# A change to a kernel

A Trainium2 kernel in Tile. Each change is traced through the code before it is run; then its result is given, and at the end why.

## The inputs

The reference program's inputs, by name, type and shape:

~~~text
L0_attn_a_x: float32 [4, 1024, 256]
L0_attn_a_W_dq: float32 [128, 256]
L0_attn_a_W_uq: float32 [256, 128]
L0_attn_a_W_dkv: float32 [128, 256]
L0_attn_a_W_uk: float32 [256, 128]
L0_attn_a_W_uv: float32 [256, 128]
L0_attn_a_W_o: float32 [256, 256]
L0_attn_b_conv_w: float32 [256, 4]
L0_attn_b_Wq: float32 [256, 128]
L0_attn_b_Wk: float32 [256, 128]
L0_attn_b_Wv: float32 [256, 256]
L0_attn_b_Wb: float32 [256, 4]
L0_attn_b_Wg: float32 [256, 256]
L0_attn_b_norm_w: float32 [64]
L0_attn_b_Wo: float32 [256, 256]
L0_ffn_wf: float32 [256, 256]
L0_ffn_uf: float32 [256, 256]
L0_ffn_bf: float32 [256]
L0_ffn_wi: float32 [256, 256]
L0_ffn_ui: float32 [256, 256]
L0_ffn_bi: float32 [256]
L0_ffn_wc: float32 [256, 256]
L0_ffn_uc: float32 [256, 256]
L0_ffn_bc: float32 [256]
L0_ffn_wo: float32 [256, 256]
L0_ffn_uo: float32 [256, 256]
L0_ffn_bo: float32 [256]
L0_ffn_in_c: float32 [256]
~~~

## The kernel

This version passes the check below. Parts that the changes do not touch are left out, as marked.

~~~python
import math
from contextlib import ExitStack
import concourse.bass as bass
import concourse.tile as tile
from concourse import mybir
from concourse.bass import ds
from concourse.masks import make_identity
from concourse._compat import with_exitstack
F32 = mybir.dt.float32
BF16 = mybir.dt.bfloat16
AF = mybir.ActivationFunctionType
ALU = mybir.AluOpType
AX = mybir.AxisListType
PSUM = bass.MemoryType.PSUM
P = 128
B, T, C = 4, 1024, 256
KC = C // P
TT = 32
NTL = T // TT
EPS = 1e-5
NEG = -1e30
NH, HS = 16, 16
QL = KVL = 128
H, DK, DV = 4, 32, 64
class Ctx:
    pass
def attention(k, w, x):
    nc, tc = k.nc, k.tc
    NT = T // P
    NG = NH // 4
    NU = B * NG
    ROW = HS
    STEPS = [
# ... lines 34 to 37 left out
    with ExitStack() as es:
        wp = es.enter_context(tc.tile_pool(name="a_w", bufs=1))
        big = es.enter_context(tc.tile_pool(name="a_big", bufs=1))
        sm = es.enter_context(tc.tile_pool(name="a_sm", bufs=2))
        dr = es.enter_context(tc.tile_pool(name="a_dram", bufs=2, space=bass.MemoryType.DRAM))
        pys = es.enter_context(tc.tile_pool(name="a_psy", bufs=1, space=PSUM))
        pss = es.enter_context(tc.tile_pool(name="a_pss", bufs=7, space=PSUM))
        batches = [Ctx() for _ in range(B)]
        units = [Ctx() for _ in range(NU)]
        for i, u in enumerate(units):
            u.b, u.g = divmod(i, NG)
        def load(b):
            bt = batches[b]
            bt.xa = big.tile([P, NT, C], F32, tag="xa", name="xa", bufs=3)
            for q in range(2):
                nc.sync.dma_start(
                    out=bt.xa[:, ds(4 * q, 4), :],
                    in_=x[b, ds(q * 512, 512), :].rearrange("(n p) d -> p n d", p=P),
                )
        load(0)
        wdqT = wp.tile([P, KC, QL], F32, name="wdqT")
        wdkvT = wp.tile([P, KC, KVL], F32, name="wdkvT")
        nc.scalar.dma_start(out=wdkvT, in_=w["W_dkvT"].rearrange("(k p) m -> p k m", p=P))
        nc.scalar.dma_start(out=wdqT, in_=w["W_dqT"].rearrange("(k p) m -> p k m", p=P))
        wq = wp.tile([P, C], F32, name="wq")
        wk = wp.tile([P, C], F32, name="wk")
        ve = wp.tile([P, C], F32, name="ve")
        mask = wp.tile([P, 512], F32, name="mask")
# ... lines 66 to 70 left out
        identb = wp.tile([P, P], BF16, name="identb")
        nc.vector.tensor_copy(identb, k.ident)
        mb = wp.tile([P, P], BF16, name="mb")
        nc.gpsimd.memset(mb, 0.0)
# ... lines 75 to 78 left out
        kbuf = [wp.tile([P, T], F32, name=f"k{i}") for i in range(3)]
        qbuf = [wp.tile([P, T], F32, name=f"q{i}") for i in range(3)]
        for i, t in enumerate(kbuf + qbuf):
            (nc.vector if i % 2 else nc.gpsimd).memset(t, 0.0)
        vb = [wp.tile([P, NT, NH, 32], F32, name=f"vb{i}") for i in range(2)]
        for t in vb:
            nc.gpsimd.memset(t, 0.0)
            nc.gpsimd.memset(t[:, :, :, ROW : ROW + 1], 1.0)
        prep = sm.tile([P, 4, 512], F32, tag="p", name="prep", bufs=3).rearrange("p j t -> p (j t)")
# ... lines 88 to 93 left out
        neg = sm.tile([P, 4, 512], F32, tag="p", name="neg", bufs=3).rearrange("p j t -> p (j t)")
# ... lines 95 to 103 left out
        ps = pss.tile([P, KC, P], F32, tag="s", name="ps_wq")
        for kc in range(KC):
            nc.tensor.transpose(ps[:, kc, :], wuq[:, kc, :], k.ident)
        nc.scalar.activation(wq, ps.rearrange("p k m -> p (k m)"), AF.Copy, scale=1.0 / math.sqrt(HS))
        ps = pss.tile([P, KVL], F32, tag="s", name="ps_p1")
        for kc in range(KC):
            nc.tensor.matmul(ps, wuq[:, kc, :], wuk[:, kc, :], start=kc == 0, stop=kc == KC - 1)
        nc.vector.tensor_copy(p1, ps)
        ps = pss.tile([P, C], F32, tag="s", name="ps_ke")
        nc.tensor.matmul(ps, p1, wdq, start=True, stop=True)
        nc.vector.tensor_copy(wk, ps)
        ps = pss.tile([P, C], F32, tag="s", name="ps_ve")
        for kc in range(KC):
            nc.tensor.matmul(ps, wuv[:, kc, :], woT[:, kc, :], start=kc == 0, stop=kc == KC - 1)
        nc.vector.tensor_copy(ve, ps)
        def stats(b, c):
            bt = batches[b]
            st = sm.tile([P, 2, 6], F32, tag="stats", name="stats")
            mv = sm.tile([P, 2, 2], F32, tag="mv", name="mv")
            rs = sm.tile([P, 2], F32, tag="rs", name="rs")
            for i in range(2):
                nc.vector.bn_stats(st[:, i, :], bt.xa[:, c + i, :])
                nc.vector.bn_aggr(mv[:, i, :], st[:, i, :])
            nc.gpsimd.tensor_scalar(rs, mv[:, :, 1], EPS, None, ALU.add)
            nc.gpsimd.tensor_tensor(rs, rs, k.mhalf[:, 0:2], ALU.pow)
            bt.xn = []
            for i in range(2):
                xn = sm.tile([P, C], F32, tag="xn", name="xn")
                nc.gpsimd.tensor_scalar(
                    xn, bt.xa[:, c + i, :], mv[:, i, 0:1], rs[:, i : i + 1], ALU.subtract, ALU.mult
                )
                bt.xn.append(xn)
        def turn(b, c, after=False):
            bt = batches[b]
            if c == 0 and not after:
                bt.xnT = big.tile([P, KC, NT, P], F32, tag="xnT", name="xnT")
            ps = pss.tile([P, KC, 2, P], F32, tag="s", name="ps_ln")
            for i in range(2):
                for kc in range(KC):
                    nc.tensor.transpose(ps[:, kc, i, :], bt.xn[i][:, ds(kc * P, P)], k.ident)
            if after:
                nc.scalar.copy(
                    k.xnT[:, :, b, ds(c * P, 2 * P)], ps.rearrange("p k n t -> p k (n t)")
                )
            else:
                nc.scalar.copy(bt.xnT[:, :, ds(c, 2), :], ps)
        def latent(b, n, name, wt):
            bt = batches[b]
            if n == 0:
                setattr(bt, name, big.tile([P, T], F32, tag=name, name=name))
            ps = pss.tile([P, 512], F32, tag="s", name="ps_lat")
            for kc in range(KC):
                nc.tensor.matmul(
                    ps, wt[:, kc, :], bt.xnT[:, kc, ds(4 * n, 4), :].rearrange("p n t -> p (n t)"),
                    start=kc == 0, stop=kc == KC - 1,
                )
            nc.scalar.copy(getattr(bt, name)[:, ds(n * 512, 512)], ps)
        def vals(b, j):
            bt = batches[b]
            ps = pss.tile([P, 2, C], F32, tag="s", name="ps_v")
            for i in range(2):
                nc.tensor.matmul(ps[:, i, :], bt.ckv[:, ds((j + i) * P, P)], ve, start=True, stop=True)
            nc.scalar.copy(
                vb[b % 2][:, ds(j, 2), :, 0:HS], ps.rearrange("p n (h d) -> p n h d", d=HS)
            )
        def feature(b, mc, n, name, wt, src):
            bt = batches[b]
            if mc == n == 0:
                setattr(bt, name, big.tile([P, KC, T], F32, tag=name, name=name))
            ps = pss.tile([P, 512], F32, tag="s", name="ps_f")
            nc.tensor.matmul(
                ps, wt[:, ds(mc * P, P)], getattr(bt, src)[:, ds(n * 512, 512)], start=True, stop=True
            )
            nc.scalar.copy(getattr(bt, name)[:, mc, ds(n * 512, 512)], ps)
        def heads(i):
            u = units[i]
            bt = batches[u.b]
            u.k, u.q = kbuf[i % 3], qbuf[i % 3]
            if i >= 3:
                nc.sync.dma_start(out=u.q[ds(ROW, 4, step=32), :], in_=u.q[ds(ROW + 1, 4, step=32), :])
            for dst, src in ((u.k, bt.kall), (u.q, bt.qall)):
                for j in range(4):
                    nc.sync.dma_start(
                        out=dst[ds(32 * j, HS), :],
                        in_=src[ds(64 * (u.g % 2) + HS * j, HS), u.g // 2, :],
                    )
        def of_batch(b):
            out = []
            for n in range(2):
                for c in (4 * n, 4 * n + 2):
                    out.append(lambda c=c: stats(b, c))
                    out.append(lambda c=c: turn(b, c))
            for n in range(2):
                out.append(lambda n=n: latent(b, n, "ckv", wdkvT))
                out.append(lambda n=n: latent(b, n, "qd", wdqT))
            for mc in range(KC):
                for n in range(2):
                    out.append(lambda mc=mc, n=n: feature(b, mc, n, "kall", wk, "ckv"))
                    out.append(lambda mc=mc, n=n: feature(b, mc, n, "qall", wq, "qd"))
            for j in range(0, NT, 2):
                out.append(lambda j=j: vals(b, j))
            return out
        def first_cells(g):
            f = k.f
            ps = pss.tile([P, KC], F32, tag="s", name="ps_z0")
            for m in range(KC):
                for kc in range(KC):
                    nc.tensor.matmul(
                        ps[:, m : m + 1], f["u" + g][:, kc, ds(m * P, P)], f["in_c"][:, kc : kc + 1],
                        start=kc == 0, stop=kc == KC - 1,
                    )
            nc.vector.tensor_tensor(f["z" + g], ps, f["b" + g], ALU.add)
        def rows(j):
            return ds(32 * j, 32)
        def quad(i, s):
            first = units[i + 1] if i + 1 < NU else None
            second = units[i] if i >= 0 else None
            qt, c0, n, half, kt = STEPS[s]
            if second is not None:
                p = sm.tile([P, 4, 512], F32, tag="p", name="p", bufs=3)
                second.p[s] = p
                q0 = 512 - n
            if first is not None and s == 0:
                first.m = sm.tile([P, 2, 4, 4], F32, tag="m", name="m")
                first.m0 = sm.tile([P, 4, 4], F32, tag="m0", name="m0")
            kinds = []
            if first is None or second is None:
                kinds.append([(first is not None, j) for j in range(4)])
            else:
                kinds += [[(False, 2), (True, 0), (False, 3), (True, 1)]]
                kinds += [[(False, 0), (True, 2), (False, 1), (True, 3)]]
            def make(kind):
                tiles = []
                diag = kt >= 4 * half
                for one, j in kind:
                    ps = pss.tile([P, 512], F32, tag="s", name="ps_s1" if one else "ps_s2")
                    tiles.append(ps)
                    if diag and not one:
                        nc.tensor.matmul(ps[:, :P], identb, mb, start=True, stop=True)
                for (one, j), ps in zip(kind, tiles):
                    if one:
                        nc.tensor.matmul(
                            ps[:, :n], first.q[rows(j), ds(qt * P, P)], first.k[rows(j), ds(c0, n)],
                            start=True, stop=True,
                        )
                    else:
                        nc.tensor.matmul(
                            ps[:, :n], second.k[rows(j), ds(kt * P, P)],
                            second.q[rows(j), ds(half * 512 + q0, n)], start=not diag, stop=True,
                            skip_group_check=diag,
                        )
                for (one, j), ps in zip(kind, tiles):
                    if not one:
                        nc.scalar.activation(p[:, j, q0:], ps[:, :n], AF.Exp)
                        continue
                    if c0 + n == (qt + 1) * P:
                        junk = sm.tile([P, 512], BF16, tag="junk", name="junk")
                        nc.vector.tensor_tensor_reduce(
                            out=junk[:, :n], in0=ps[:, :n], in1=mask[:, 512 - n :], scale=1.0,
                            scalar=-3e38 if qt < 4 else first.m0[:, j, qt - 4 : qt - 3],
                            op0=ALU.add, op1=ALU.max, accum_out=first.m[:, qt // 4, j, qt % 4 : qt % 4 + 1],
                        )
                    else:
                        nc.vector.tensor_reduce(
                            first.m0[:, j, qt - 4 : qt - 3], ps[:, :n], AX.X, ALU.max
                        )
            make(kinds[0])
# ... lines 271 to 274 left out
        def greatest(i, half):
            u = units[i]
            ps = pss.tile([16, P], F32, tag="s", name="ps_m")
            nc.tensor.transpose(ps, u.m[:, half].rearrange("p j q -> p (j q)"), k.ident)
            mT = sm.tile([16, P], F32, tag="mT", name="mT")
            nc.scalar.copy(mT, ps)
            d = dr.tile([16, P], F32, tag="md", name="md")
            nc.sync.dma_start(out=d, in_=mT)
            nc.sync.dma_start(
                out=u.q[ds(ROW, 4, step=32), ds(half * 512, 512)],
                in_=d.rearrange("(j q) t -> j (q t)", j=4),
            )
        def values(i, s):
# ... lines 288 to 291 left out
            if kt == 0:
                u.y = pys.tile([P, 512], F32, tag="y", name="ps_y")
# ... lines 294 to 298 left out
            if last:
                u.ys = sm.tile([P, 512], F32, tag="ys", name="ys")
                nc.scalar.copy(u.ys, u.y)
        def weighed(i, half):
            u = units[i]
            xa = batches[u.b].xa
            pt = pss.tile([P, 4, 4, 32], F32, tag="s", name="ps_yT")
            for n in range(4):
                nc.tensor.transpose(
                    pt[:, n].rearrange("p j r -> p (j r)"), u.ys[:, ds(n * P, P)], k.ident
                )
            rec = sm.tile([P, 4, 4], F32, tag="rec", name="rec")
            nc.vector.reciprocal(rec, pt[:, :, :, ROW])
            yt = sm.tile([P, 4, 4, HS], F32, tag="yt", name="yt")
# ... lines 313 to 316 left out
            nc.gpsimd.tensor_tensor(xs, xs, yt.rearrange("p n j d -> p n (j d)"), ALU.add)
            if u.g == NG - 1:
                nc.sync.dma_start(
                    out=k.x1[u.b, ds(512 * half, 512), :].rearrange("(n p) d -> p n d", p=P),
                    in_=xa[:, ds(4 * half, 4), :],
                )
        LAG = 2
        with tc.manual_schedule():
# ... lines 325 to 327 left out
            for b in range(1, 3):
                load(b)
            heads(0)
            heads(1)
            rest = now[16:]
            for i in range(-1, NU):
                if i >= 0 and i % NG == 0 and i // NG + 1 < B:
                    rest += of_batch(i // NG + 1)
                if i > NG and i % NG == 1:
                    for c in range(0, NT, 2):
                        rest.append(lambda b=i // NG - 1, c=c: stats(b, c))
                        rest.append(lambda b=i // NG - 1, c=c: turn(b, c, True))
                if i == NG + 1:
                    rest += [lambda g=g: first_cells(g) for g in "fic"]
                left = NG - 1 - i % NG if i >= 0 else 1
                share = -(-len(rest) // left) if left > 0 else len(rest)
                places = [[] for _ in range(24)]
                for a, f in enumerate(rest[:share]):
                    places[2 + a * 21 // max(share, 1)].append(f)
                rest = rest[share:]
                if i + 1 < NU:
                    places[10].append(lambda i=i: greatest(i + 1, 0))
                if 0 <= i < NU - 2:
                    places[18 if i % NG == 2 else 4].append(lambda i=i: heads(i + 2))
                if i >= 0:
                    units[i].p = {}
                    places[0].insert(0, lambda i=i: greatest(i, 1))
                    places[13].insert(0, lambda i=i: weighed(i, 0))
                if i >= 1:
                    places[5].insert(0, lambda i=i: weighed(i - 1, 1))
                for s in range(12):
                    run = quad(i, s)
                    next(run)
                    for f in places[2 * s]:
                        f()
                    at = i * 12 + s - LAG
                    if at >= 0:
                        values(*divmod(at, 12))
# ... lines 366 to 368 left out
                if i == 1:
                    k.load_ffn()
                if i == NG + 2:
                    load(B - 1)
            for at in range(NU * 12 - LAG, NU * 12):
                values(*divmod(at, 12))
            weighed(NU - 1, 1)
def feed_and_delta(k, w, out):
    nc, tc, f = k.nc, k.tc, k.f
    GT = 8
    SUB = 7
    LAG = GT + SUB + 3
    W = TT + 1
    with ExitStack() as es:
        wp = es.enter_context(tc.tile_pool(name="d_w", bufs=1))
        hp = es.enter_context(tc.tile_pool(name="d_h", bufs=6))
        big = es.enter_context(tc.tile_pool(name="d_big", bufs=1))
        sm = es.enter_context(tc.tile_pool(name="d_sm", bufs=1))
        kp = es.enter_context(tc.tile_pool(name="d_keep", bufs=LAG))
        io = es.enter_context(tc.tile_pool(name="d_io", bufs=2))
        dr = es.enter_context(tc.tile_pool(name="d_dram", bufs=2, space=bass.MemoryType.DRAM))
        pps = es.enter_context(tc.tile_pool(name="d_ps", bufs=2, space=PSUM))
        pzu = es.enter_context(tc.tile_pool(name="d_psz", bufs=1, space=PSUM))
        poo = es.enter_context(tc.tile_pool(name="d_pso", bufs=1, space=PSUM))
        pq = es.enter_context(tc.tile_pool(name="d_ps4", bufs=1, space=PSUM))
        wa = wp.tile([P, KC, 2 * P + H], F32, name="wa")
        wv = wp.tile([P, KC, C], F32, name="wv")
        wg = wp.tile([P, KC, C], F32, name="wg")
        wo = wp.tile([P, KC, C], F32, name="wo")
        cw = wp.tile([P, KC, 4], F32, name="cw")
        normw = wp.tile([P, 1], F32, name="normw")
# ... lines 400 to 407 left out
        half = wp.tile([P, H], F32, name="half")
        nc.gpsimd.memset(half, 0.5)
        mp = wp.tile([P, B, TT], F32, name="mp")
# ... lines 411 to 419 left out
        inv = [wp.tile([P, H, P], F32, name=f"inv{i}") for i in range(3)]
        for t in inv:
            nc.gpsimd.memset(t, 0.0)
        sbd = wp.tile([P, B, C], F32, name="sbd")
        nc.gpsimd.memset(sbd, 0.0)
        hist = wp.tile([P, KC, B, 3], F32, name="hist")
        nc.gpsimd.memset(hist, 0.0)
        BT = 4
        BL = BT * TT
        blocks = [Ctx() for _ in range(NTL // BT)]
        tiles = [Ctx() for _ in range(NTL)]
        groups = [Ctx() for _ in range(NTL // GT)]
        def enter(n):
            bl = blocks[n]
            bl.x = io.tile([P, BT, C], F32, tag="xb", name="xb", bufs=1)
            for b in range(B):
                nc.sync.dma_start(
                    out=bl.x[ds(b * TT, TT)],
                    in_=k.x2[b, ds(n * BL, BL), :].rearrange("(c t) d -> t c d", t=TT),
                )
        def stats(o, i):
            st = sm.tile([P, 2, 6], F32, tag="stats", name="stats")
            o.mv = sm.tile([P, 2, 2], F32, tag="mv", name="mv", bufs=2)
            for j in range(2):
                nc.vector.bn_stats(st[:, j, :], o.x[:, 2 * i + j, :])
                nc.vector.bn_aggr(o.mv[:, j, :], st[:, j, :])
        def spread(o):
            rs = o.rs = sm.tile([P, 2, 2], F32, tag="rs", name="rs")
            nc.gpsimd.tensor_scalar(rs[:, :, 0], o.mv[:, :, 1], EPS, None, ALU.add)
            nc.gpsimd.tensor_tensor(rs[:, :, 0], rs[:, :, 0], k.mhalf[:, 0:2], ALU.pow)
            nc.gpsimd.tensor_tensor(rs[:, :, 1], o.mv[:, :, 0], rs[:, :, 0], ALU.mult)
            nc.gpsimd.tensor_scalar(rs[:, :, 1], rs[:, :, 1], -1.0, None, ALU.mult)
        def norm(o, i):
            o.xn = []
            for j in range(2):
                xn = sm.tile([P, C], F32, tag="xn", name="xn", bufs=2)
                nc.scalar.activation(
                    xn, o.x[:, 2 * i + j, :], AF.Identity, bias=o.rs[:, j, 1:2], scale=o.rs[:, j, 0:1]
                )
                o.xn.append(xn)
        def padded(n):
            bl = blocks[n]
            bl.xp = big.tile([P, KC, B, 3 + BL], F32, tag="xp", name="xp")
            nc.gpsimd.tensor_copy(bl.xp[:, :, :, 0:3], hist)
        def norm_T(n, i):
            bl = blocks[n]
            ps = pps.tile([P, KC, B, 2, TT], F32, tag="ps1", name="ps_ln")
            for j in range(2):
                for kc in range(KC):
                    nc.tensor.transpose(ps[:, kc, :, j, :], bl.xn[j][:, ds(kc * P, P)], k.ident)
            nc.scalar.copy(
                bl.xp[:, :, :, ds(3 + 2 * i * TT, 2 * TT)], ps.rearrange("p k b c t -> p k b (c t)")
            )
            if i == 1:
                nc.gpsimd.tensor_copy(hist, bl.xp[:, :, :, BL:])
        def tap(n, kc):
            bl = blocks[n]
            if kc == 0:
                bl.h = hp.tile([P, KC, BT, B, TT], F32, tag="h", name="h")
            if kc == 0:
                bl.ch = []
            bl.ch.append(sm.tile([P, B, BL], F32, tag="ch", name="ch", bufs=2))
            nc.scalar.activation(bl.ch[kc], bl.xp[:, kc, :, 0:BL], AF.Copy, scale=cw[:, kc, 0:1])
        def conv(n, kc):
            bl = blocks[n]
            for i in range(1, 4):
                nc.vector.scalar_tensor_tensor(
                    bl.ch[kc], bl.xp[:, kc, :, ds(i, BL)], cw[:, kc, i : i + 1], bl.ch[kc], ALU.mult, ALU.add
                )
        def silu(n, kc):
            bl = blocks[n]
            nc.scalar.activation(
                bl.h[:, kc].rearrange("p c b t -> p b c t"),
                bl.ch[kc].rearrange("p b (c t) -> p b c t", t=TT), AF.Silu,
            )
        def hT(c, kc):
            return blocks[c // BT].h[:, kc, c % BT].rearrange("p b t -> p (b t)")
        def project(dst, c, wt):
            for kc in range(KC):
                nc.tensor.matmul(dst, hT(c, kc), wt[:, kc, :], start=kc == 0, stop=kc == KC - 1)
        def keys(c):
            r = tiles[c]
            pa = pps.tile([P, 2 * P + H], F32, tag="ps1", name="ps_kq")
            project(pa, c, wa)
            r.k = kp.tile([P, P], F32, tag="k", name="k", bufs=LAG + 1)
            r.q = sm.tile([P, P + H], F32, tag="q", name="q", bufs=2)
            nc.scalar.copy(r.k, pa[:, 0:P])
            nc.scalar.copy(r.q, pa[:, P:])
            r.sq = sm.tile([P, 2 * H, DK], F32, tag="sq", name="sq")
            sq = r.sq.rearrange("p h d -> p (h d)")
            nc.scalar.activation(sq[:, 0:P], r.k, AF.Square)
            nc.scalar.activation(sq[:, P:], r.q[:, 0:P], AF.Square)
        def lengths(c):
            r = tiles[c]
            rn = sm.tile([P, 2 * H], F32, tag="rn", name="rn")
# ... lines 515 to 522 left out
            r.nq = kp.tile([P, H], F32, tag="nq", name="nq", bufs=LAG + 1)
            nc.gpsimd.tensor_scalar(r.nq, rn[:, H:], EPS, None, ALU.mult)
        def vals(c):
            r = tiles[c]
            pv = pps.tile([P, C], F32, tag="ps1", name="ps_v")
            project(pv, c, wv)
            r.v = sm.tile([P, C], F32, tag="v", name="v", bufs=2)
            nc.scalar.copy(r.v, pv)
        def turn(c):
            r = tiles[c]
            pt = pps.tile([P, 2, P], F32, tag="ps1", name="ps_T")
            nc.tensor.transpose(pt[:, 0, :], r.k, k.ident)
            nc.tensor.transpose(pt[:, 1, :], r.q[:, 0:P], k.ident)
            r.kv = kp.tile([P, 4 * P], F32, tag="kv", name="kv")
            r.T = r.kv[:, 0 : 2 * P].rearrange("p (a t) -> p a t", a=2)
            nc.scalar.copy(r.T, pt)
        def products(c):
            r, g = tiles[c], groups[c // GT]
            ps = pq.tile([P, H, 512], F32, tag="ps4", name="ps_a")
# ... lines 542 to 544 left out
            if c % GT == 0:
                g.a = dr.tile([GT, B, H, TT, W], F32, tag="ad", name="ad")
            at = sm.tile([P, H, B, W], F32, tag="at", name="at")
# ... lines 548 to 557 left out
        def scores(t):
            r = tiles[t]
            ps = pq.tile([P, H, 512], F32, tag="ps4", name="ps_p")
            for h in range(H):
                rows = ds(DK * h, DK)
                nc.tensor.matmul(ps[:, h, 0:P], r.T[rows, 0, :], r.T[rows, 1, :], start=True, stop=True)
            r.pm = sm.tile([P, H, P], F32, tag="pm", name="pm")
            nc.vector.tensor_tensor(
                r.pm, ps[:, :, 0:P],
                mp.rearrange("p b t -> p (b t)").unsqueeze(1).broadcast_to([P, H, P]), ALU.mult,
            )
        def fetch(g):
            g.m = big.tile([P, TT, W], F32, tag="m", name="m")
            nc.sync.dma_start(out=g.m, in_=g.a.rearrange("c b h j i -> (c b h) j i"))
        def substitution(g):
            m = g.m
            g.c = sm.tile([P, 2, TT], F32, tag="gc", name="gc")
# ... lines 575 to 584 left out
            def finish(c0, n):
                cols = m[:, :, ds(c0, n)]
                nc.gpsimd.tensor_tensor(
                    cols, cols, g.c[:, 0].unsqueeze(2).broadcast_to([P, TT, n]), ALU.mult
                )
                nc.gpsimd.affine_select(
                    out=cols, in_=cols, compare_op=ALU.is_ge, fill=0.0, base=c0,
                    pattern=[[-1, TT], [1, n]], channel_multiplier=0,
                )
                nc.gpsimd.tensor_copy(diag[:, ds(c0, n)], g.c[:, 0, ds(c0, n)])
            for j in range(1, TT - 1):
                n = TT - 1 - j
                t = sm.tile([P, 256], F32, tag="mt", name="mt", bufs=2)
# ... lines 598 to 609 left out
            g.d = dr.tile([GT, B, H, TT, TT], F32, tag="md", name="md")
            nc.sync.dma_start(out=g.d.rearrange("c b h j i -> (c b h) j i"), in_=m[:, :, 0:TT])
            yield 0
        TOTAL = 1400 + sum(2 * j * (TT - 1 - j) + 200 for j in range(1, TT - 1))
        def substitute(s, share):
            g, i = divmod(s - GT - 2, GT)
            if s < GT + 2 or i >= SUB or g >= len(groups):
                return
            g = groups[g]
            if i == 0 and not hasattr(g, "run"):
                g.run, g.done = substitution(g), 0
            want = TOTAL * (i + share) / SUB
            while g.done < want - 100 or (i == SUB - 1 and share == 1):
                n = next(g.run, None)
                if n is None:
                    break
                g.done += n
        def place(c):
            r, g = tiles[c], groups[c // GT]
            r.inv = inv[c % len(inv)]
            for b in range(B):
                nc.sync.dma_start(
                    out=r.inv[ds(b * TT, TT), :, ds(b * TT, TT)],
                    in_=g.d[c % GT, b].rearrange("h j i -> j h i"),
                )
        def from_state(t):
            r = tiles[t]
            r.po = poo.tile([P, C], F32, tag="o", name="ps_o")
            r.z = r.kv[:, 2 * P :]
            if t == 0:
                return
            pz = pzu.tile([P, C], F32, tag="zu", name="ps_z")
            for a, dst in ((0, pz), (1, r.po)):
                for b in range(B):
                    cols = ds(b * TT, TT)
                    nc.tensor.matmul(
                        dst[cols, :], r.T[:, a, cols], sbd[:, b, :], start=True, stop=a == 0,
                        skip_group_check=a == 1,
                    )
                if a == 0:
                    z = sm.tile([P, C], F32, tag="z", name="z")
                    nc.vector.tensor_tensor(z, r.z, pz, ALU.subtract)
                    r.z = z
        def solve(t):
            r = tiles[t]
            pu = pzu.tile([P, C], F32, tag="zu", name="ps_u")
            for h in range(H):
                cols = ds(h * DV, DV)
                nc.tensor.matmul(pu[:, cols], r.inv[:, h, :], r.z[:, cols], start=True, stop=True)
            r.u = sm.tile([P, C], F32, tag="u", name="u")
            nc.scalar.copy(r.u, pu)
        def state(t):
            r = tiles[t]
            if t == NTL - 1:
                return
            pd = pq.tile([P, B, 512], F32, tag="ps4", name="ps_d")
            for b in range(B):
                rows = ds(b * TT, TT)
                nc.tensor.matmul(pd[:, b, 0:C], r.k[rows, :], r.u[rows, :], start=True, stop=True)
            for h in range(H):
                rows, cols = ds(DK * h, DK), ds(DV * h, DV)
# ... lines 671 to 673 left out
        def gate(t):
            r = tiles[t]
            pg = pps.tile([P, C], F32, tag="ps1", name="ps_g")
            project(pg, t, wg)
            r.gs = sm.tile([P, C], F32, tag="gs", name="gs", bufs=2)
            nc.scalar.activation(r.gs, pg, AF.Silu)
        def within(t):
            r = tiles[t]
            for h in range(H):
                cols = ds(h * DV, DV)
                nc.tensor.matmul(
                    r.po[:, cols], r.pm[:, h, :], r.u[:, cols], start=t == 0, stop=True,
                    skip_group_check=True,
                )
            r.osq = sm.tile([P, H, DV], F32, tag="osq", name="osq")
            nc.scalar.activation(r.osq.rearrange("p h d -> p (h d)"), r.po, AF.Square)
        def scale(t):
            r = tiles[t]
            r.og = sm.tile([P, H, DV], F32, tag="og", name="og", bufs=2)
            nc.vector.tensor_tensor(r.og.rearrange("p h d -> p (h d)"), r.po, r.gs, ALU.mult)
            ms = sm.tile([P, H], F32, tag="ms", name="ms")
            nc.vector.tensor_reduce(ms, r.osq, AX.X, ALU.add)
            nc.gpsimd.tensor_scalar(ms, ms, 1.0 / DV, None, ALU.mult)
            nc.gpsimd.tensor_tensor(ms, ms, r.nq, ALU.add)
            nc.gpsimd.tensor_tensor(ms, ms, k.mhalf[:, 0:H], ALU.pow)
            nc.gpsimd.tensor_tensor(r.og, r.og, ms.unsqueeze(2).broadcast_to([P, H, DV]), ALU.mult)
        def turn_out(t):
            r = tiles[t]
            pt = pps.tile([P, KC, P], F32, tag="ps1", name="ps_oT")
            for kc in range(KC):
                nc.tensor.transpose(pt[:, kc, :], r.og[:, ds(2 * kc, 2), :], k.ident)
            r.oT = sm.tile([P, KC, P], F32, tag="oT", name="oT")
            nc.scalar.copy(r.oT, pt)
        def regain(n):
            bl = blocks[n]
            bl.r = io.tile([P, BT, C], F32, tag="xr", name="xr")
            for b in range(B):
                nc.sync.dma_start(
                    out=bl.r[ds(b * TT, TT)],
                    in_=k.x2[b, ds(n * BL, BL), :].rearrange("(c t) d -> t c d", t=TT),
                )
        def result(t):
            r, bl = tiles[t], blocks[t // BT]
            pf = pps.tile([P, C], F32, tag="ps1", name="ps_f")
            for kc in range(KC):
                nc.tensor.matmul(pf, r.oT[:, kc, :], wo[:, kc, :], start=kc == 0, stop=kc == KC - 1)
            y = sm.tile([P, C], F32, tag="f", name="f", bufs=2)
            nc.scalar.copy(y, pf)
            xs = bl.r[:, t % BT, :]
            nc.gpsimd.tensor_tensor(xs, xs, y, ALU.add)
            if t % BT == BT - 1:
                n = t // BT
                for b in range(B):
                    nc.sync.dma_start(
                        out=k.x3[b, ds(n * BL, BL), :].rearrange("(c t) d -> t c d", t=TT),
                        in_=bl.r[ds(b * TT, TT)],
                    )
        banks = [(pps, "ps1"), (pzu, "zu"), (pps, "ps1"), (poo, "o")]
        state_ = Ctx()
        e = wp.tile([P, NTL // BT, C], F32, name="e")
        def gates(n, t, m):
            if t == m == 0:
                state_.new, state_.bank = [], 0
            if m == 0:
                state_.cur, state_.new = state_.new, []
            cols = ds(n * 512, 512)
            act = []
            for g, fn in (("f", AF.Sigmoid), ("i", AF.Sigmoid), ("c", AF.Tanh)):
                pool, tag = banks[state_.bank % len(banks)]
                state_.bank += 1
                ps = pool.tile([P, 512], F32, tag=tag, name="ps_gate")
                for kc in range(KC):
                    nc.tensor.matmul(
                        ps, f["w" + g][:, kc, ds(m * P, P)], k.xnT[:, kc, t, cols],
                        start=kc == 0, stop=t == 0 and kc == KC - 1,
                    )
                if t > 0:
                    for kc in range(KC):
                        nc.tensor.matmul(
                            ps, f["u" + g][:, kc, ds(m * P, P)], state_.cur[kc],
                            start=False, stop=kc == KC - 1,
                        )
                bias = f[("z" if t == 0 else "b") + g]
                a = kp.tile([P, 512], F32, tag="kv", name="gate")
                nc.scalar.activation(a, ps, fn, bias=bias[:, m : m + 1])
                act.append(a)
            new = kp.tile([P, 512], F32, tag="kv", name="cell")
            nc.gpsimd.tensor_tensor(act[1], act[1], act[2], ALU.mult)
            if t == 0:
                nc.vector.scalar_tensor_tensor(
                    new, act[0], f["in_c"][:, m : m + 1], act[1], ALU.mult, ALU.add
                )
            else:
                nc.vector.tensor_tensor(act[0], act[0], state_.cur[m], ALU.mult)
                nc.vector.tensor_tensor(new, act[0], act[1], ALU.add)
            state_.new.append(new)
        def extra(q, new):
            ps = pps.tile([P, C], F32, tag="ps1", name="ps_e")
            for kc in range(KC):
                nc.tensor.matmul(
                    ps, new[kc][:, ds(q % 4 * P, P)], f["uo"][:, kc, :], start=kc == 0, stop=kc == KC - 1
                )
            nc.vector.tensor_tensor(e[:, q, :], ps, f["bo"], ALU.add)
        posns = [Ctx() for _ in range(NTL // BT)]
        def residual(q, x, name):
            posns[q].x = io.tile([P, B, C], F32, tag="xi", name=name)
            nc.sync.dma_start(out=posns[q].x, in_=x[:, ds(q * P, P), :].rearrange("b p d -> p b d"))
        def fed(q, b, to):
            x = posns[q].x
            ps = pps.tile([P, C], F32, tag="ps1", name="ps_h")
            for kc in range(KC):
                nc.tensor.matmul(
                    ps, k.xnT[:, kc, b, ds(q * P, P)], f["wo"][:, kc, :], start=kc == 0, stop=kc == KC - 1
                )
            h = sm.tile([P, C], F32, tag="hh", name="hh", bufs=2)
            nc.vector.tensor_tensor(h, ps, e[:, q, :], ALU.add)
            nc.scalar.activation(h, h, AF.Tanh)
            nc.gpsimd.tensor_tensor(x[:, b, :], x[:, b, :], h, ALU.add)
            if b == B - 1:
                nc.sync.dma_start(out=to[:, ds(q * P, P), :].rearrange("b p d -> p b d"), in_=x)
        def turned(o, dst):
            ps = pps.tile([P, KC, 2, P], F32, tag="ps1", name="ps_ln")
            for j in range(2):
                for kc in range(KC):
                    nc.tensor.transpose(ps[:, kc, j, :], o.xn[j][:, ds(kc * P, P)], k.ident)
            nc.scalar.copy(dst, ps)
        def woven(groups, shadows):
            done = 0
            for i, g in enumerate(groups):
                g()
                upto = len(shadows) * (i + 1) // len(groups)
                for a in shadows[done:upto]:
                    a()
                done = upto
        def half_gates(n):
            return [lambda t=t, m=m: gates(n, t, m) for t in range(B) for m in range(KC)]
        def last_norms():
            o = Ctx()
            def get(n):
                o.x = io.tile([P, 4, C], F32, tag="xi", name="xl")
                nc.sync.dma_start(
                    out=o.x, in_=k.x1[B - 1, ds(n * 512, 512), :].rearrange("(n p) d -> p n d", p=P)
                )
            parts = []
            for n in range(2):
                parts.append(lambda n=n: get(n))
                for i in range(2):
                    at = n * 512 + i * 2 * P
                    parts.append(lambda i=i: (stats(o, i), spread(o)))
                    parts.append(lambda i=i: norm(o, i))
                    parts.append(lambda at=at: turned(
                        o, k.xnT[:, :, B - 1, ds(at, 2 * P)].rearrange("p k (n t) -> p k n t", n=2)
                    ))
            return parts
        def second_norm(q, i):
            return [
                lambda: stats(posns[q], i), lambda: spread(posns[q]), lambda: norm(posns[q], i),
                lambda: turned(posns[q], k.xnT[:, :, ds(2 * i, 2), ds(q * P, P)]),
            ]
        with tc.manual_schedule():
            NQ = NTL // BT
# ... lines 835 to 837 left out
            AHEAD = 3
            for q in range(AHEAD):
                shadows.append(lambda q=q: residual(q, k.x1, "x1"))
                shadows += [lambda q=q, b=b: fed(q, b, k.x2) for b in range(B)]
                if q == 0:
                    shadows.append(lambda: enter(0))
            for i in range(2):
                shadows.append(lambda i=i: stats(blocks[0], i))
                shadows.append(lambda i=i: (spread(blocks[0]), norm(blocks[0], i)))
                if i == 0:
# ... lines 848 to 853 left out
            for kc in range(KC):
                silu(0, kc)
            new = state_.new
            for q in range(NQ // 2, NQ):
                extra(q, new)
            stats(blocks[1], 0)
            later = {}
            for q in range(NQ):
                for i in range(2):
                    s = max(NTL + 2 * q + i, BT * q + LAG + 6 + i)
                    if s < NTL + LAG + 1:
                        later[s] = (q, i)
            for s in range(NTL + LAG + 1):
                c = s if s < NTL else None
                c1 = s - 1 if 0 <= s - 1 < NTL else None
                t = s - LAG if 0 <= s - LAG < NTL else None
                t1 = s - LAG - 1 if 0 <= s - LAG - 1 < NTL else None
                tn = s - LAG + 1 if 0 <= s - LAG + 1 < NTL else None
                n, i = s // BT + 1, s % BT
                normed = n < len(blocks) and i < 2
                convolved = n < len(blocks) and i >= 2
                q, b = s // BT + AHEAD, s % BT
                feeding = q < NQ
                second = second_norm(*later[s]) if s in later else None
                soon = later.get(s + 1)
                if (s - 1) % GT == 0 and 0 < (s - 1) // GT <= len(groups):
                    fetch(groups[(s - 1) // GT - 1])
                if tn is not None:
                    place(tn)
                if t is not None and t % BT == 0:
                    regain(t // BT)
                if feeding and b == 0:
                    residual(q, k.x1, "x1")
                if soon is not None and soon[1] == 0:
                    residual(soon[0], k.x3, "x3")
                if t is not None:
                    from_state(t)
                    scores(t)
                if normed:
                    spread(blocks[n])
                if second is not None:
                    second[1]()
                if c1 is not None:
                    turn(c1)
                    lengths(c1)
                if convolved:
                    tap(n, i - 2)
                substitute(s, 0.6 if normed else 1)
                if t is not None:
                    solve(t)
                if c is not None:
                    keys(c)
                if t is not None:
                    state(t)
                if t1 is not None:
                    turn_out(t1)
                if normed:
                    if i == 0:
                        padded(n)
                    norm(blocks[n], i)
                if second is not None:
                    second[2]()
                if t is not None:
                    within(t)
                    scale(t)
                if c is not None:
                    vals(c)
                if tn is not None:
                    gate(tn)
                if convolved:
                    conv(n, i - 2)
                if feeding:
                    fed(q, b, k.x2)
                substitute(s, 1)
                if normed and i == 0:
                    stats(blocks[n], 1)
                if c1 is not None:
                    products(c1)
                if t1 is not None:
                    result(t1)
                if normed:
                    norm_T(n, i)
                if normed and i == 1 and n + 1 < len(blocks):
                    enter(n + 1)
                if second is not None:
                    second[3]()
                if soon is not None:
                    second_norm(*soon)[0]()
                if convolved:
                    silu(n, i - 2)
                if i == 3 and n + 1 < len(blocks):
                    stats(blocks[n + 1], 0)
            rest = [(q, i) for q in range(NQ) for i in range(2) if (q, i) not in later.values()]
            shadows = []
            for q, i in rest:
                if i == 0:
                    shadows.append(lambda q=q: residual(q, k.x3, "x3"))
                shadows += second_norm(q, i)
            woven(half_gates(0), shadows)
            new = state_.new
            shadows = [lambda q=q: extra(q, new) for q in range(NQ // 2)]
            for q in range(NQ // 2):
                shadows.append(lambda q=q: residual(q, k.x3, "x3"))
                shadows += [lambda q=q, b=b: fed(q, b, out) for b in range(B)]
            woven(half_gates(1), shadows)
            new = state_.new
            for q in range(NQ // 2, NQ):
                extra(q, new)
            for q in range(NQ // 2, NQ):
                residual(q, k.x3, "x3")
                for b in range(B):
                    fed(q, b, out)
@with_exitstack
def model_kernel(ctx, tc, w, out):
# ... lines 968 to 970 left out
    const = ctx.enter_context(tc.tile_pool(name="const", bufs=1))
    dram = ctx.enter_context(tc.tile_pool(name="dram", bufs=1, space=bass.MemoryType.DRAM))
    k.ident = const.tile([P, P], F32, name="ident")
    make_identity(nc, k.ident)
    k.mhalf = const.tile([P, 8], F32, name="mhalf")
    nc.gpsimd.memset(k.mhalf, -0.5)
    k.xnT = const.tile([P, KC, B, T], F32, name="xnT")
    k.x1, k.x2, k.x3 = (dram.tile([B, T, C], F32, name=f"x{i}") for i in (1, 2, 3))
    f = k.f = {}
    for g in "fico":
        for a in "wu":
            f[a + g] = const.tile([P, KC, C], F32, name=f"ffn_{a}{g}")
    for n in ("bf", "bi", "bc", "in_c", "zf", "zi", "zc"):
        f[n] = const.tile([P, KC], F32, name=f"ffn_{n}")
    f["bo"] = const.tile([P, C], F32, name="ffn_bo")
    def load_ffn():
        for g in "fico":
            for a in "wu":
                nc.sync.dma_start(out=f[a + g], in_=w[f"{a}{g}T"].rearrange("(k p) m -> p k m", p=P))
        for n in ("bf", "bi", "bc", "in_c"):
            nc.sync.dma_start(out=f[n], in_=w[n].rearrange("(k p) -> p k", p=P))
        nc.sync.dma_start(out=f["bo"], in_=w["bo"].partition_broadcast(P))
# ... lines 993 to 995 left out
_INS = [
    ("x", "L0_attn_a_x", False),
    ("W_dq", "L0_attn_a_W_dq", False),
    ("W_dqT", "L0_attn_a_W_dq", True),
    ("W_uq", "L0_attn_a_W_uq", False),
    ("W_dkvT", "L0_attn_a_W_dkv", True),
    ("W_uk", "L0_attn_a_W_uk", False),
    ("W_uv", "L0_attn_a_W_uv", False),
    ("W_oT", "L0_attn_a_W_o", True),
    ("conv_w", "L0_attn_b_conv_w", False),
    ("Wq", "L0_attn_b_Wq", False),
    ("Wk", "L0_attn_b_Wk", False),
    ("Wv", "L0_attn_b_Wv", False),
    ("Wb", "L0_attn_b_Wb", False),
    ("Wg", "L0_attn_b_Wg", False),
    ("norm_w", "L0_attn_b_norm_w", False),
    ("Wo", "L0_attn_b_Wo", False),
    ("wfT", "L0_ffn_wf", True),
    ("ufT", "L0_ffn_uf", True),
    ("bf", "L0_ffn_bf", False),
    ("wiT", "L0_ffn_wi", True),
    ("uiT", "L0_ffn_ui", True),
    ("bi", "L0_ffn_bi", False),
    ("wcT", "L0_ffn_wc", True),
    ("ucT", "L0_ffn_uc", True),
    ("bc", "L0_ffn_bc", False),
    ("woT", "L0_ffn_wo", True),
    ("uoT", "L0_ffn_uo", True),
    ("bo", "L0_ffn_bo", False),
    ("in_c", "L0_ffn_in_c", False),
]
def kernel(**inputs):
# ... lines 1028 to 1031 left out
    from concourse.bass_utils import run_bass_kernel_spmd as _run
    nc = _bacc.Bacc("TRN2", target_bir_lowering=False, num_devices=1)
    arrays, args = {}, {}
    for name, of, transposed in _INS:
        a = _np.asarray(inputs[of])
        a = _np.ascontiguousarray(a.T if transposed else a)
        arrays[f"in_{name}_dram"] = a
        args[name] = nc.dram_tensor(
            f"in_{name}_dram", a.shape, _mybir.dt.from_np(a.dtype), kind="ExternalInput"
        ).ap()
    out = nc.dram_tensor("out_0_dram", (B, T, C), F32, kind="ExternalOutput").ap()
    with _tile.TileContext(nc) as tc:
        model_kernel(tc, args, out)
    r = _run(nc, [arrays], core_ids=[0])
    return r.results[0]["out_0_dram"]
~~~

## The check

Each version is built for the chip and then run in the instruction-level simulator with its race detector on. The run must end, and the outputs must be finite and agree with the reference within bounds. A version can fail by a data race, a semaphore race, a deadlock, NaN or inf, wrong values, a read of memory that it has not written, or a refusal by the build. The simulator fills memory that was never written with NaN and refuses most reads of bytes that still belong to an earlier tile. Tile gives a tile its slot at its first write; tiles of one tag take their slots in the order in which the code first writes them, while other ready work may be reordered; a deadlock over slots is found when the kernel is built.

## Change 1, to the kernel above

~~~diff
--- before.py
+++ after.py
@@ -48,6 +48,7 @@
             u.b, u.g = divmod(i, NG)
         def load(b):
             bt = batches[b]
+            bt.xn = {}
             bt.xa = big.tile([P, NT, C], F32, tag="xa", name="xa", bufs=3)
             for q in range(2):
                 nc.sync.dma_start(
@@ -126,13 +127,13 @@
                 nc.vector.bn_aggr(mv[:, i, :], st[:, i, :])
             nc.gpsimd.tensor_scalar(rs, mv[:, :, 1], EPS, None, ALU.add)
             nc.gpsimd.tensor_tensor(rs, rs, k.mhalf[:, 0:2], ALU.pow)
-            bt.xn = []
+            bt.xn[c] = []
             for i in range(2):
-                xn = sm.tile([P, C], F32, tag="xn", name="xn")
+                xn = sm.tile([P, C], F32, tag="xn", name="xn", bufs=4)
                 nc.gpsimd.tensor_scalar(
                     xn, bt.xa[:, c + i, :], mv[:, i, 0:1], rs[:, i : i + 1], ALU.subtract, ALU.mult
                 )
-                bt.xn.append(xn)
+                bt.xn[c].append(xn)
         def turn(b, c, after=False):
             bt = batches[b]
             if c == 0 and not after:
@@ -140,7 +141,7 @@
             ps = pss.tile([P, KC, 2, P], F32, tag="s", name="ps_ln")
             for i in range(2):
                 for kc in range(KC):
-                    nc.tensor.transpose(ps[:, kc, i, :], bt.xn[i][:, ds(kc * P, P)], k.ident)
+                    nc.tensor.transpose(ps[:, kc, i, :], bt.xn[c][i][:, ds(kc * P, P)], k.ident)
             if after:
                 nc.scalar.copy(
                     k.xnT[:, :, b, ds(c * P, 2 * P)], ps.rearrange("p k n t -> p k (n t)")
@@ -187,12 +188,14 @@
                         out=dst[ds(32 * j, HS), :],
                         in_=src[ds(64 * (u.g % 2) + HS * j, HS), u.g // 2, :],
                     )
+        def normed(b, after=False):
+            out = [lambda c=c: stats(b, c) for c in range(0, NT, 2)]
+            for i, c in enumerate(range(0, NT, 2)):
+                out.insert(min(2 * i + 2, len(out)), lambda c=c: turn(b, c, after))
+            return out
         def of_batch(b):
             out = []
-            for n in range(2):
-                for c in (4 * n, 4 * n + 2):
-                    out.append(lambda c=c: stats(b, c))
-                    out.append(lambda c=c: turn(b, c))
+            out += normed(b)
             for n in range(2):
                 out.append(lambda n=n: latent(b, n, "ckv", wdkvT))
                 out.append(lambda n=n: latent(b, n, "qd", wdqT))
@@ -334,9 +337,12 @@
                 if i >= 0 and i % NG == 0 and i // NG + 1 < B:
                     rest += of_batch(i // NG + 1)
                 if i > NG and i % NG == 1:
-                    for c in range(0, NT, 2):
-                        rest.append(lambda b=i // NG - 1, c=c: stats(b, c))
-                        rest.append(lambda b=i // NG - 1, c=c: turn(b, c, True))
+                    late = normed(i // NG - 1, True)
+                    early = rest[: (len(rest) + 1) // 2] if i // NG + 1 < B else rest
+                    rest = rest[len(early) :]
+                    mixed = [(j / len(late), f) for j, f in enumerate(late)]
+                    mixed += [((j + 0.5) / len(early), f) for j, f in enumerate(early)]
+                    rest = [f for _, f in sorted(mixed, key=lambda a: a[0])] + rest
                 if i == NG + 1:
                     rest += [lambda g=g: first_cells(g) for g in "fic"]
                 left = NG - 1 - i % NG if i >= 0 else 1
@@ -778,9 +784,9 @@
         def residual(q, x, name):
             posns[q].x = io.tile([P, B, C], F32, tag="xi", name=name)
             nc.sync.dma_start(out=posns[q].x, in_=x[:, ds(q * P, P), :].rearrange("b p d -> p b d"))
-        def fed(q, b, to):
+        def fed(q, b, to, bank=(pps, "ps1")):
             x = posns[q].x
-            ps = pps.tile([P, C], F32, tag="ps1", name="ps_h")
+            ps = bank[0].tile([P, C], F32, tag=bank[1], name="ps_h")
             for kc in range(KC):
                 nc.tensor.matmul(
                     ps, k.xnT[:, kc, b, ds(q * P, P)], f["wo"][:, kc, :], start=kc == 0, stop=kc == KC - 1
@@ -860,7 +866,7 @@
             later = {}
             for q in range(NQ):
                 for i in range(2):
-                    s = max(NTL + 2 * q + i, BT * q + LAG + 6 + i)
+                    s = max(NTL + 2 * q + i, BT * q + LAG + 8 + i)
                     if s < NTL + LAG + 1:
                         later[s] = (q, i)
             for s in range(NTL + LAG + 1):
@@ -875,7 +881,7 @@
                 q, b = s // BT + AHEAD, s % BT
                 feeding = q < NQ
                 second = second_norm(*later[s]) if s in later else None
-                soon = later.get(s + 1)
+                soon, early = later.get(s + 1), later.get(s + 3)
                 if (s - 1) % GT == 0 and 0 < (s - 1) // GT <= len(groups):
                     fetch(groups[(s - 1) // GT - 1])
                 if tn is not None:
@@ -884,8 +890,6 @@
                     regain(t // BT)
                 if feeding and b == 0:
                     residual(q, k.x1, "x1")
-                if soon is not None and soon[1] == 0:
-                    residual(soon[0], k.x3, "x3")
                 if t is not None:
                     from_state(t)
                     scores(t)
@@ -913,6 +917,8 @@
                     norm(blocks[n], i)
                 if second is not None:
                     second[2]()
+                if early is not None and early[1] == 0:
+                    residual(early[0], k.x3, "x3")
                 if t is not None:
                     within(t)
                     scale(t)
@@ -920,10 +926,10 @@
                     vals(c)
                 if tn is not None:
                     gate(tn)
+                if feeding:
+                    fed(q, b, k.x2, banks[1 + s % 2 * 2] if s < LAG else banks[0])
                 if convolved:
                     conv(n, i - 2)
-                if feeding:
-                    fed(q, b, k.x2)
                 substitute(s, 1)
                 if normed and i == 0:
                     stats(blocks[n], 1)
~~~

### Trace

1. The hunks in order.
 - `load`: adds `bt.xn = {}`.
 - `stats`/`turn`: `bt.xn` becomes a dict keyed by `c`; SBUF tag `xn` in `a_sm` goes from 2 to 4 slots of [128,256] F32.
 - `normed(b, after)`: a new work list; `of_batch` uses it.
 - The `i % NG == 1` branch: mixes late norms with pending batch work.
 - `fed`: takes `bank`, default `(pps, "ps1")`.
 - `later`: constant `LAG + 6` becomes `LAG + 8`.
 - `early = later.get(s + 3)`; `residual(..., k.x3, ...)` on tag `xi` moves to after `second[2]()`.
 - `fed` moves before `conv` and uses tags `zu`/`o` while `s < LAG`.

2. Is `bt.xn[c]` always set before `turn` reads it, and can the dict be wiped in between? `load` runs for batch 0 first, for 1 and 2 before the loop, and for 3 at the end of i=6; `of_batch(3)` enters at i=8. No batch is loaded twice. `normed` starts as [s0,s2,s4,s6]; the inserts at 2, 4, 6, 7 give s0,s2,t0,s4,t2,s6,t4,t6. Each turn follows its stats, and `c=c` binds the index.

3. Do four `xn` slots suffice? s0 and s2 take all four. s4 needs the slots of s0, whose readers, the t0 transposes, are earlier in the list; s6 likewise needs t2's... corrected: s6 needs the slots of s2, freed by t2, also earlier. Every slot wait points backward in code order.

4. Can another batch's norms fall between, with five or more tiles live? `of_batch` has 8+4+8+4=24 items.
 - i=4: `rest` is empty before, left=3, share=8: exactly `normed(2)` is consumed.
 - i=5: rest=16, early=8, late=`normed(0, True)`. The mix alternates late, early. With 8 more and three `first_cells`, 27 items; share=14 takes late 0..6 and early 0..6.
 - i=6: 13 items, beginning with t6 and early 7.
 - i=8: `normed(3)` alone. i=9: 24 items, share 12; i=10: 12.
 - i=13: `rest` is empty and `early=[]`, so the division by `len(early)` is never evaluated; eight items run four and four.
 No two norm lists overlap.

5. Late norms now run at i=5 rather than i=6. Is `xa` of batch 0 final? `weighed(3,1)` is put in at i=4, `places[5]`; `weighed(3,0)` is at i=3, `places[13]`. The first late stats are at i=5, place 2. The add into `xs` precedes. For batch 1, unit 7's second half is at i=8, and the norms start at i=9; batch 2 ends with unit 11 at i=12, norms at i=13. `load(3)` reuses batch 0's `xa` slot at the end of i=6, after its last stats at i=5.

6. Is the delayed batch work still ready for `heads`? At i=6 `heads(8)` sits at place 18 and needs `mc=0` features. Early 4..6 ran at i=5; early 7, the last one, is index 1 of 13, place 2+21//13=3. `heads(9)` follows at i=7; `heads(10)` needs `mc=1`, done at i=6. The vals items are indices 6..9, the last at place 16 of i=6, well before unit 8's values. At i=10 early 7 is index 3 of 12, place 7; `heads(12)` is at 18. Does the single `kall` slot lose data still read? `heads(7)` reads batch 1 at i=5 place 4, while early 4 writes the new tile at item 9, place 2+189//14=15. That order holds.

7. SBUF space, as `xn` grows by 2048 bytes in a full phase. Bytes per partition over printed tiles, padded to 32:
 - const: 512+32+32768+16384+224+1024=50944.
 - `a_w`: 2048+3072+2048+512+24576+32768=65024.
 - `a_big`: 24576+8192+4096+4096+8192+8192=57344.
 - `a_sm`: p 24576, xn 4096, stats/mv/rs 256, m/m0 384, junk 2048, mT 1024, ys 4096, rec 128, yt 2048: 38656.
 Sum 211968. The Trainium skill gives about 208 KiB usable, about 212,800, leaving about 800. Some setup lines are left out; `wuq`, `wuk` and the like may be views of `prep`/`neg`, but that is not shown. The printed tiles fit, narrowly.

8. `fed` on `zu`/`o`. `banks` is defined before the loop. Even s gives `banks[1]`=(pzu,"zu"); odd gives `banks[3]`=(poo,"o"). Could this meet `from_state` or `solve`? Those need t=s-18≥0, while the banks are used for s≤17. The last uses are `zu` at s=16 and `o` at s=17; each `ps` is read by the DVE add before the next tile of its tag, in code order, and Tile makes the slot wait for that read. [128,256] F32 is 1 KiB, one bank; `start=kc == 0` clears it. At s=18 `within` starts afresh with `start=t == 0`. For s=18, 19 (q=7) the tag is `ps1` again. `fed` and `conv` share no tile, so the swap is free of data effects.

9. Residual reads of x3. `later`: s=max(32+2q+i, 4q+26+i), giving q=0:32, 1:34, 2:36, 3:38, 4:42, 5:46, 6:50. Loads come at 29,31,33,35,39,43,47. x3 block q is stored by `result` at t=4q+3, s=4q+22: 22,26,30,34,38,42,46. Each load comes after its store in code, so Tile orders the DRAM access.

10. Does the load three steps early deadlock on two `xi` slots? q=2's load at s=33 needs q=0's slot, whose last reader `norm(posns[0], 1)` is `second[2]()` at s=33, just before the load. q=3 at s=35 follows q=1's norm at 35. q=4 at 39 follows q=2's at 37; q=6 at 47 follows q=4's at 43. The fed uses of x1 end at s=19.

11. The split pair: (6,0) is in `later` at 50, but (6,1) would be 51, not below 51. So `rest`=(6,1),(7,0),(7,1). (6,1) gets no residual, as i=1; `posns[6].x` was loaded at s=47 and is still live, because `residual(7)` comes after its four lambdas and takes q=5's slot, freed at 47. Its stats, spread, norm and turned are all issued. `half_gates(0)` reads columns of q 0..3, all turned inside the loop; q=6 and 7 finish in the shadows before `half_gates(1)`.

12. Weighing: no data, slot or bank fault follows from printed lines. The riskiest access is the early x3 load into `xi`, closed by its position after `second[2]()`. The remaining doubt is the SBUF margin of about 1 KiB. The forecast is a pass.

Verdict before the run: it passes the check (chance of passing: 84 in 100).

### Result

The version passed the check. It also gave the right result on a Trainium2 chip.

## Why change 1 passed

A near version produced NaN or inf:

~~~text
NonfiniteError: x3_70 has 131072 nan elements, 100%
~~~

From that version to this one:

~~~diff
--- before.py
+++ after.py
@@ -867,5 +867,5 @@
             for q in range(NQ):
                 for i in range(2):
-                    s = max(NTL + 2 * q + i, BT * q + LAG + 6 + i)
+                    s = max(NTL + 2 * q + i, BT * q + LAG + 8 + i)
                     if s < NTL + LAG + 1:
                         later[s] = (q, i)
~~~

The place most easily broken is the second-norm load of x3. It now runs three steps before the step that `later` gives its block, whose stats read it one step before that: `early` is `later.get(s + 3)` and the load follows `second[2]()`. Block q of x3 is stored by `result` at t = 4q+3, that is at s = 4q+22. With `BT * q + LAG + 8 + i` and LAG = 18, q = 4, 5, 6 are placed by `later` at 42, 46, 50 and loaded at 39, 43, 47, after their stores at 38, 42, 46. For q = 0 to 3 the other term of `max` governs: loads at 29, 31, 33, 35 against stores at 22, 26, 30, 34.

In the near version `+ 6` puts q = 4, 5, 6 at 40, 44, 48, so the loads fall at 37, 41, 45, one step before each store is written in the code. No earlier write exists for Tile to order the read after, so the load takes unwritten DRAM, which the check fills with NaN. The message's 131072 elements equal 128·4·256, one block of x3 as one `residual` loads it; a block is stored whole, so 100% NaN fits. Likely it is q = 4, the first such load.

Before the change `+ 6` was enough, because the load ran only one step ahead: q = 4 at s = 39. The deciding rule is program order in the code.

The trace in hindsight. The forecast was right. Step 9 decided it: it set the seven x3 loads beside the seven stores and found each load later in the code. Step 12 credits the early load to its place after `second[2]()`, which closes only the `xi` slot question of step 10; the order against the store rests on `LAG + 8`, as step 9's numbers show. Step 7 rested on left-out lines for the SBUF total; its printed sum of 211968 bytes recounts, and the build's acceptance settles that the whole fits. The pass on the check and on the chip also leaves no open doubt about the four `xn` slots or the borrowed `zu` and `o` banks in these runs.

To carry over. When a change issues a load of a DRAM tile more steps ahead of its use, recompute for every block the step of the load and the step of the store that fills it, and check that the use was pushed back enough to keep the load later in the code.
